# A change to a kernel

A Trainium2 kernel in raw Bass. Each change is traced through the code before it is run; then its result is given, and at the end why.

## The inputs

The reference program's inputs, by name, type and shape:

~~~text
L0_attn_a_hidden_states: float32 [2, 512, 512]
L0_attn_a_q_codes: int32 [512, 4096]
L0_attn_a_q_scales: float32 [4, 4096]
L0_attn_a_k_codes: int32 [512, 1024]
L0_attn_a_k_scales: float32 [4, 1024]
L0_attn_a_v_codes: int32 [512, 1024]
L0_attn_a_v_scales: float32 [4, 1024]
L0_attn_a_o_codes: int32 [4096, 512]
L0_attn_a_o_scales: float32 [32, 512]
L0_attn_b_Wq: float32 [512, 512]
L0_attn_b_Wk: float32 [512, 128]
L0_attn_b_Wv: float32 [512, 128]
L0_attn_b_Wo: float32 [512, 512]
L0_ffn_gate_w: float32 [8, 512]
L0_ffn_lora_A: float32 [8, 64, 512]
L0_ffn_lora_B: float32 [8, 512, 64]
~~~

## The kernel

This version passes the check below. Parts that the changes do not touch are left out, as marked.

~~~python
from contextlib import ExitStack
import numpy as np
import concourse.bass as bass
from concourse import mybir
F32 = mybir.dt.float32
F16 = mybir.dt.float16
BF16 = mybir.dt.bfloat16
I32 = mybir.dt.int32
U32 = mybir.dt.uint32
ALU = mybir.AluOpType
ACT = mybir.ActivationFunctionType
AX = mybir.AxisListType.X
P = 128
B, S, D = 2, 512, 512
TOK = B * S
NT = TOK // P
ST = S // P
KT = D // P
EPS = 1e-5
A_HEADS, KV_HEADS, A_HD = 32, 8, 128
GROUP = A_HEADS // KV_HEADS
B_HEADS, B_HD = 32, 16
# ... lines 23 to 64 left out
T_OFF = {0: 0, 1: S, 3: S + 3 * P, 2: 2 * S}
# ... lines 66 to 72 left out
SETS = 2 * KV_HEADS
BOTH = 2
SET_STEPS = ((0, 3), (0, 2), (BOTH, 1), (1, 3), (1, 2))
CTX_STEPS = SETS - 3
B_STEPS = [(_q, _c, _i) for _q in range(2) for _c, _i in SET_STEPS]
for _q in range(SETS - 1):
    B_STEPS += [(_q + 2, _c, _i) for _c, _i in SET_STEPS[:4] if _q + 2 < SETS]
    B_STEPS += [(_q - 2, "ctx", 0)] if _q >= 2 else []
    B_STEPS += [(_q + 2, _c, _i) for _c, _i in SET_STEPS[4:] if _q + 2 < SETS]
STEP_AT = {step: i for i, step in enumerate(B_STEPS)}
# ... lines 83 to 87 left out
MAX_AT = 3 * B_HD
MAX_DN, MAX_W = 2.0 ** -15, -2.0 ** 15
LOADS = 10
SPARE_LOAD = SETS * LOADS - 3
# ... lines 92 to 97 left out
def set_place(q):
    return q % KV_HEADS, q // KV_HEADS
def step_bank(at):
    return 4 - 2 * (at % 2) if at < EARLY else 2 * (at % 2)
def ctx_bank(quad):
    return KEY_BANKS[SPARE_LOAD % 3] if quad == SETS - 2 else CTX_BANK
# ... lines 104 to 109 left out
def ring_holder(kind, k, place):
    i = ring_place(kind, k) - 4
    while i >= -28:
        held, back = RING[i % 28], i < 0
        before = held[0] in ("cc", "oo")
        if place == "start":
            there = not back and held[0] == "n"
        elif place == "first":
            there = held[0] == "n" if back else not before
        elif place == "last":
            there = back or held[0] != "n"
        elif place == "tail":
# ... lines 122 to 128 left out
def build(nc, t_in, out):
    ctx = ExitStack()
    with ctx:
        def sb(name, shape, dt):
            return ctx.enter_context(nc.sbuf_tensor(name, shape, dt))
        def sem(name):
            return ctx.enter_context(nc.semaphore(name))
        banks = ctx.enter_context(nc.psum_tensor("bank", [P, 8, 512], F32))
# ... lines 137 to 144 left out
        mask_w = sb("mask_w", [P, S], BF16)
        mask_b = mask_w[:, S - P:S]
# ... lines 147 to 205 left out
        cos_a = sa("cos_a", [P, S], F32)
        sin_a = sa("sin_a", [P, S], F32)
# ... lines 208 to 213 left out
        rt1 = sa("rt1", [P, 2, S], F32)
        rt2 = sa("rt2", [P, 2, S], F32)
# ... lines 216 to 232 left out
        qt_b = sb("qt_b", [P, B_HEADS // 2, TOK], F16)
# ... lines 234 to 265 left out
        m_stack = sb("m_stack", [P, 2, 2, ST, P], F16)
        m_turned = rows
        m_rows = m_stack[:].rearrange("p k c i n -> p k c (i n)")
        def key_bank(load):
            return bank[KEY_BANKS[load % 3]]
        def a_bank(i, s):
            return (s % 2, 0) if i == 3 else A_BANK[i]
        def a_rows(i, s):
            bk, o = a_bank(i, s)
            return bank[bk][:, o:o + (i + 1) * P]
        def turned_back(i, s):
            return a_rows(i, s).rearrange("p (c n) -> p c n", n=P)[:, ::-1]
        def heads_v(v, t):
            return v[:, t, 0:KV_HEADS * B_VD].rearrange("p (h d) -> p h d", d=B_VD)[:, :, 0:B_HD]
        d_const, d_ident, d_scale, d_out = (sem(n) for n in ("d_const", "d_ident", "d_scale", "d_out"))
        d_x = [sem(f"d_x{t}") for t in range(ST)] + [sem("d_x_rest")]
        d_raw, amaxw_done, redw, invw_done = ([sem(f"{n}{i}") for i in range(2)] for n in (
            "d_raw", "amaxw_done", "redw", "invw_done"))
        w_scaled, whi_done, wlo_done = (sem(n) for n in ("w_scaled", "whi_done", "wlo_done"))
        consts, chain, amaxq_done, redq, invq_done, eight_done, act_ready, top_done = (
            sem(n) for n in ("consts", "chain", "amaxq_done", "redq", "invq_done", "eight_done", "act_ready", "top_done"))
        ln_stat, ln_rstd, xn_ready, xt_ps, xthi_done, xt_done = (sem(n) for n in (
            "ln_stat", "ln_rstd", "xn_ready", "xt_ps", "xthi_done", "xt_done"))
        d_code = {n: sem(f"d_code_{n}") for n in ("q", "kv", "o")}
        d_wscale = {n: sem(f"d_wscale_{n}") for n in ("q", "kv", "o")}
        wfull_done, d_table = sem("wfull_done"), sem("d_table")
        code_first, q3_32, first_32, first_hi, shift_ready = (
            sem(n) for n in ("code_first", "q3_32", "first_32", "first_hi", "shift_ready"))
        whi, w32_done, q_code, kv_code, o_code = (sem(n) for n in ("whi", "w32_done", "q_code", "kv_code", "o_code"))
        q_w, kv_w, o_w = sem("q_w"), sem("kv_w"), sem("o_w")
        proj_ps, proj_read, rot_ready, rothi_done, rot_done, vhi_done = (sem(n) for n in (
            "proj_ps", "proj_read", "rot_ready", "rothi_done", "rot_done", "vhi_done"))
        s_ps, smax_done, shift_done, exp_done, rsum_down, rden_done, phi_done, plo_done = (sem(n) for n in (
            "s_ps", "smax_done", "shift_done", "exp_done", "rsum_down", "rden_done", "phi_done", "plo_done"))
        d_turned, d_rows = ([sem(f"{n}{i}") for i in range(2)] for n in ("d_turned", "d_rows"))
        ctx_ps, ctxhi_done, ctx_done, o_ps, o_added = (sem(n) for n in (
            "ctx_ps", "ctxhi_done", "ctx_done", "o_ps", "o_added"))
        g_ps, dif_done, ex_done, gate_step, h_ps, h_done, hs_done, mt_ps, mthi_done, mt_done, y_ps, y_added = (
            sem(n) for n in ("g_ps", "dif_done", "ex_done", "gate_step", "h_ps", "h_done", "hs_done",
                             "mt_ps", "mthi_done", "mt_done", "y_ps", "y_added"))
        bq_ps, bkv_ps, bq_mul, bk_mul, bq_rot, bk_rot, bq_hi, bk_hi, bv_done, bq_lo, bk_lo = (
            sem(n) for n in ("bq_ps", "bkv_ps", "bq_mul", "bk_mul", "bq_rot", "bk_rot", "bq_hi", "bk_hi",
                             "bv_done", "bq_lo", "bk_lo"))
        bkept, zeros_done, stacks_set = (sem(n) for n in ("bkept", "zeros_done", "stacks_set"))
# ... lines 310 to 315 stand in the diff
                             "bctxt", "bctx_ps", "bctx"))
        def load_codes(eng, n, j):
            if n == "kv":
                for i, m in enumerate(n):
                    eng.dma_start(kvcode[:, i], t_in[f"{m}_codes"][bass.ds(j, 1)].rearrange("o p g n -> (o p) g n")
                                  ).then_inc(d_code[n], 16)
            else:
                eng.dma_start({"q": qcode, "o": ocode}[n][:],
                              t_in[f"{n}_codes"][bass.ds(j, 1)].rearrange("o p g n -> (o p) g n")
                              ).then_inc(d_code[n], 16)
        def load_scales(eng, n, j):
            if n == "kv":
                for i, m in enumerate(n):
                    eng.dma_start(kvscale[:, i].rearrange("p g n -> p (g n)"),
                                  t_in[f"{m}_scales"][bass.ds(j * 512, 512)].partition_broadcast(P)).then_inc(d_wscale[n], 16)
            else:
                eng.dma_start({"q": qscale, "o": oscale}[n][:].rearrange("p g n -> p (g n)"),
                              t_in[f"{n}_scales"][bass.ds(j * 2048, 2048)].partition_broadcast(P)).then_inc(d_wscale[n], 16)
# ... lines 334 to 339 stand in the diff
        N_CONST = 3
        @block.sync
        def _(sp):
            x_in = t_in["x"].rearrange("b s d -> (b s) d").rearrange("(t p) d -> p t d", p=P)
            sp.dma_start(scn, t_in["scales"]).then_inc(d_scale, 16)
            sp.dma_start(ident[:], t_in["ident"]).then_inc(d_ident, 16)
            for t in range(ST):
                sp.dma_start(x[:, t], x_in[:, t]).then_inc(d_x[t], 16)
            load_codes(sp, "q", 0)
            load_scales(sp, "q", 0)
            for dst, src in ((cos_a, "cos_a"), (sin_a, "sin_a"), (mask_f, "mask")):
                sp.dma_start(dst[:], t_in[src]).then_inc(d_const, 16)
            sp.dma_start(x[:, ST:NT, :], x_in[:, ST:NT, :]).then_inc(d_x[ST], 16)
            load_codes(sp, "o", 0)
            load_scales(sp, "o", 0)
            for dst, src in ((cos_b, "cos_b"), (sin_b, "sin_b")):
                sp.dma_start(dst[:], t_in[src]).then_inc(d_table, 16)
            sp.dma_start(sel_f[:], t_in["sel"]).then_inc(d_sel, 16)
            def turn_head(j, s, first):
                sp.wait_ge(plo_done, 32 * j + 4 * s + 4)
                if not (first and s < 2):
                    sp.wait_ge(ctx_ps, 8 * j + s - 1)
                sp.dma_start_transpose(p_turned[:, s % 2], p_row[:, s % 2].rearrange("p c n -> p (c n)")
                                       ).then_inc(d_turned[s % 2], 16)
            for j in range(KV_HEADS):
                for s in range(8):
                    turn_head(j, s, j == 0)
            def turn_rows(c, t):
                sp.wait_ge(xt_done, NT * c + t + 1)
                sp.dma_start_transpose(xt[:, :, :, t * P:(t + 1) * P].rearrange("p i k n -> p (i k) n"),
                                       rows[:, t % 2].rearrange("p i n -> p (i n)")).then_inc(d_rows[t % 2], 16)
            def turn_hidden(ph, t):
                place, _ = m_place(ph, t)
                sp.wait_ge(mt_done, 2 * NT * ph + t + 1)
                if t >= 3:
                    sp.wait_ge(y_ps, 2 * NT * ph + t - 2)
                elif ph:
                    sp.wait_ge(y_ps, 2 * NT * ph)
                sp.dma_start_transpose(mt[:, place].rearrange("p i (k n) -> p (i k) n", n=P),
                                       m_rows[:, t % 2].rearrange("p i n -> p (i n)")).then_inc(d_m[place], 16)
            for t in range(NT):
                turn_rows(1, t)
            for t in range(NT):
                turn_hidden(0, t)
            def turn_queries(t):
                sp.wait_ge(bq_lo, t + 1)
                sp.dma_start_transpose(qt_b[:, :, t * P:(t + 1) * P], q_stack[:, t % 2]).then_inc(d_q[t % 2], 16)
            def turn_keys(t):
                sp.wait_ge(bk_lo, t + 1)
# ... lines 389 to 429 stand in the diff
            o_out = out.rearrange("b s d -> (b s) d").rearrange("(t p) d -> p t d", p=P)
            for t in range(3):
                turn_hidden(1, t)
            for t in range(NT):
                if t + 3 < NT:
                    turn_hidden(1, t + 3)
                sp.wait_ge(y_added, NT + B * ST + t + 1)
                sp.dma_start(o_out[:, t, :], x[:, t, :]).then_inc(d_out, 16)
            sp.wait_ge(d_out, 16 * NT)
        @block.gpsimd
        def _(pool):
            pool.memset(minus_half[:], -0.5).then_inc(consts, 1)
            pool.memset(one[:], 1.0).then_inc(consts, 1)
            pool.memset(ones_q[:], 1.0).then_inc(consts, 1)
            pool.iota(iota_e[:], pattern=[[1, EXPERTS]], base=0, channel_multiplier=0,
                      allow_small_or_imprecise_dtypes=True).then_inc(consts, 1)
            pool.memset(mask_w[:, 0:S - P], 0.0).then_inc(consts, 1)
            pool.wait_ge(consts, 4)
            def ln_rsqrt(c, t):
                pool.wait_ge(ln_stat, 3 * (NT * c + t) + 3)
                pool.tensor_tensor(rstd[:, t:t + 1], mv[:, t, 1:2], minus_half[:], ALU.pow).then_inc(ln_rstd, 1)
            def dequant(n, code, scale, hi, lo):
                pool.tensor_tensor(hi, code, scale, ALU.mult).then_inc(whi, 1)
                pool.tensor_tensor(code, code, scale, ALU.mult).then_inc(w32_done, 1)
                pool.wait_ge(whi, n + 1)
                pool.wait_ge(w32_done, n + 1)
                return pool.tensor_tensor(lo, code, hi, ALU.subtract)
            def deq_kv(j, i, n):
                pool.wait_ge(kv_code, j)
                pool.wait_ge(d_wscale["kv"], 32 * j + 32)
                flat = lambda a: a[:, i].rearrange("p g n -> p (g n)")
                dequant(n, flat(kvcode_f), flat(kvscale), flat(wkv_hi), flat(wkv_lo)).then_inc(kv_w, 1)
            def deq_q(j, h, n):
                pool.wait_ge(q_code, j)
                pool.wait_ge(d_wscale["q"], 16 * j + 16)
                c = slice(h * P, (h + 1) * P)
                dequant(n, qcode_f[:, :, c], qscale[:, :, c], wq_hi[:, :, c], wq_lo[:, :, c]).then_inc(q_w, 1)
            def deq_o(j, half, g, n):
                pool.wait_ge(o_code, j + 1)
# ... lines 469 to 530 left out
            def first_place(name):
# ... lines 532 to 534 left out
                c = slice(int(name[1]) * P, (int(name[1]) + 1) * P)
# ... lines 536 to 579 left out
            def w_low(n, part, parts):
                pool.wait_ge(whi_done, WEIGHTS.index(n) + 1)
                w = W_COLS[n] // parts
                c = slice(part * w, (part + 1) * w)
# ... lines 584 to 622 left out
            w_low("b_kv", 1, 2)
            ln_rsqrt(2, 2)
            ln_rsqrt(2, 3)
            for t in range(ST, NT):
                w_low("b_o", t - ST, 4)
                ln_rsqrt(2, t)
            for t in range(NT - 2, NT):
                place, landed = m_place(0, t)
                pool.wait_ge(d_m[place], landed)
            pool.memset(m_stack[:].rearrange("p k c i n -> p (k c i n)").bitcast(F32), 0.0).then_inc(zeros_done, 1)
            twice = float(np.full(2, MAX_W, np.float16).view(np.float32)[0])
            pool.memset(q_stack[:].rearrange("p i n -> p (i n)").bitcast(F32).rearrange(
                "p (g w) -> p g w", w=B_ST // 2)[:, :, MAX_AT // 2:], 0.0).then_inc(stacks_set, 1)
            pool.memset(k_stack.rearrange("p i n -> p (i n)").bitcast(F32).rearrange(
                "p (g w) -> p g w", w=B_ST // 2)[:, :, MAX_AT // 2:], twice).then_inc(stacks_set, 1)
            def keys_low(t):
                pool.wait_ge(bk_hi, t + 1)
                st = k_stack[:, t % 2].rearrange("p (h e a d) -> p h e a d", h=KV_HEADS, e=4, a=2)
                rk = rk1[:, t % 2].rearrange("p (h d) -> p h d", d=B_HD).unsqueeze(2)
                pool.tensor_tensor(st[:, :, 0:4:2, 1], rk.broadcast_to([P, KV_HEADS, 2, B_HD]), st[:, :, 0:4:2, 0],
                                   ALU.subtract).then_inc(bk_lo, 1)
            def queries_rot(t):
                i2 = t % 2
                pool.wait_ge(bq_mul, t + 1)
                pool.tensor_tensor(rq1[:, i2], rq1[:, i2], rq2[:, i2], ALU.add).then_inc(bq_rot, 1)
            def keys_rot(t):
                i2 = t % 2
                pool.wait_ge(bk_mul, t + 1)
                pool.tensor_tensor(rk1[:, i2], rk1[:, i2], rk2[:, i2], ALU.add).then_inc(bk_rot, 1)
            def queries_low(t):
                i2 = t % 2
                pool.wait_ge(bq_hi, t + 1)
                st = q_stack[:, i2].rearrange("p (h a e d) -> p h a e d", h=B_HEADS, a=2, e=2)
                pool.tensor_tensor(st[:, :, 1, 0], rq1[:, i2].rearrange("p (h d) -> p h d", d=B_HD), st[:, :, 0, 0],
                                   ALU.subtract).then_inc(bq_lo, 1)
            def b_split(q, c):
                n = 2 * q + c
                m = smax_b[:, q % 2, c].rearrange("p f i -> p i f")
                low = low_b[:, c].rearrange("p f i -> p i f")
                term = m_stack[:, q % 2, c].rearrange("p i (f n) -> p i f n", f=2)[:, :, :, MAX_AT:MAX_AT + 2]
                pool.wait_ge(bs_read, STEP_AT[(q,) + LAST_OF[c]] + 1)
                if q >= 2:
                    pool.wait_ge(d_mturn[c], 16 * (q - 1))
                pool.tensor_tensor(low, m, max_dn[:].unsqueeze(1).broadcast_to([P, ST, 2]), ALU.mult).then_inc(bsplit, 1)
                pool.wait_ge(bsplit, 2 * n + 1)
                pool.tensor_tensor(term[..., 0], low, one[:].unsqueeze(1).broadcast_to([P, ST, 2]), ALU.mult
                                   ).then_inc(bsplit, 1)
                pool.wait_ge(bsplit, 2 * n + 2)
                pool.tensor_tensor(term[..., 1], low, term[..., 0], ALU.subtract).then_inc(bsplit_done, 1)
            def b_keep(q, kt, loads):
                pool.wait_ge(bexp, LOADS * q + loads)
                home = GROUP * ((q + 1) % 2)
                block = pt[:, home:home + GROUP, T_OFF[kt]:T_OFF[kt] + P]
                pool.affine_select(block, block, [[0, GROUP], [1, P]], ALU.is_ge, 0.0, base=0, channel_multiplier=-1).then_inc(bkept, 1)
            for t in range(NT):
                queries_rot(t)
                if t:
                    keys_low(t - 1)
                if t == NT - 1:
                    b_split(0, 1)
                keys_rot(t)
                if t == NT - 2:
                    pool.wait_ge(zeros_done, 5)
                    b_split(0, 0)
                queries_low(t)
            keys_low(NT - 1)
            b_split(1, 0)
            b_split(1, 1)
            for q in range(SETS):
                if q + 2 < SETS:
                    b_split(q + 2, 0)
                b_keep(q, 0, 6)
                b_keep(q, 1, 8)
                if q + 2 < SETS:
                    b_split(q + 2, 1)
                b_keep(q, 2, LOADS)
                b_keep(q, 3, LOADS)
            for t in range(NT):
                ln_rsqrt(3, t)
            weighted(1)
        @block.scalar
        def _(act):
            def ln_hi(c, t):
                act.wait_ge(xt_ps, NT * (c // 2) + t + 1)
                act.activation(xt_hi[:, :, t * P:(t + 1) * P],
                               bank[LN_BANK[c][t]][:].rearrange("p (k n) -> p k n", k=KT),
# ... lines 709 to 722 left out
            def first_codes(name):
# ... lines 724 to 728 left out
                else:
                    h = slice(int(name[1]) * P, (int(name[1]) + 1) * P)
# ... lines 731 to 734 left out
            def first_high(name):
# ... lines 736 to 742 left out
                else:
                    h = slice(int(name[1]) * P, (int(name[1]) + 1) * P)
# ... lines 745 to 790 left out
            def b_exps(q, which):
                home = GROUP * ((q + 1) % 2)
                for i in which:
                    if q == 1 and i == 0:
                        act.wait_ge(bq_lo, NT)
                    if q == 1 and i == 5:
                        act.wait_ge(d_q[0], 16 * HALF)
                        act.wait_ge(d_q[1], 16 * HALF)
                    act.wait_ge(bk_ps, LOADS * q + i + 1)
                    ps = key_bank(LOADS * q + i)
                    if i < 8:
                        f, part, c = i % 2, i // 2 % 2, i // 4
                        act.activation(pt[:, home + 2 * c + f, part * S:(part + 1) * S], ps, ACT.Exp,
                                       scale=c_score_b[:, 0:1]).then_inc(bexp, 1)
                    else:
                        f = i - 8
                        act.activation(pt[:, home + f:home + f + 3:2, 2 * S:TRI], ps.rearrange("p (c n) -> p c n", c=2),
                                       ACT.Exp, scale=c_score_b[:, 0:1]).then_inc(bexp, 1)
# ... lines 809 to 944 left out
            def gate_exp(ph, h):
                ts = slice(h * HALF, (h + 1) * HALF)
# ... lines 947 to 953 left out
                for t in range(3):
                    h_out(ph, t)
                    row_hi(c, 5 + t)
                h_out(ph, 3)
                gate_exp(ph, 0)
                h_out(ph, 4)
                h_out(ph, 5)
                rows_high(ph, 0)
                h_out(ph, 6)
                rows_high(ph, 1)
                gate_exp(ph, 1)
                h_out(ph, NT - 1)
                for t in range(2, NT):
                    rows_high(ph, t)
                    if ph == 0:
                        w, n = beside[t - 2]
                        w(n)
            experts(0)
            def stack_high(t):
                i2 = t % 2
                act.wait_ge(bk_mul, t + 1)
                act.activation(heads_v(bv, t), bank[6 + t % 2][:, P:2 * P].rearrange("p (h d) -> p h d", d=B_HD),
                               ACT.Copy, scale=PROJ_DN_B).then_inc(bv_done, 1)
                act.wait_ge(bq_rot, t + 1)
                if t >= 2:
                    act.wait_ge(d_q[t % 2], 16 * (t // 2))
                st = q_stack[:, i2].rearrange("p (h a e d) -> p h a e d", h=B_HEADS, a=2, e=2)
                rq = rq1[:, i2].rearrange("p (h d) -> p h d", d=B_HD).unsqueeze(2)
                act.activation(st[:, :, 0], rq.broadcast_to([P, B_HEADS, 2, B_HD]), ACT.Copy).then_inc(bq_hi, 1)
                act.wait_ge(bk_rot, t + 1)
                if t >= 2:
                    act.wait_ge(d_k[t % 2], 16 * (t // 2))
                st = k_stack[:, i2].rearrange("p (h e a d) -> p h e a d", h=KV_HEADS, e=4, a=2)
                rk = rk1[:, i2].rearrange("p (h d) -> p h d", d=B_HD).unsqueeze(2)
                act.activation(st[:, :, :, 0], rk.broadcast_to([P, KV_HEADS, 4, B_HD]), ACT.Copy).then_inc(bk_hi, 1)
            ln_hi(2, 0)
            ln_hi(2, 1)
            for t in range(NT):
                if t + 2 < NT:
# ... lines 993 to 1004 stand in the diff
            row_hi(3, 1)
            m_high(NT + ST + 2, 1.0)
            m_high(NT + ST + 3, 1.0)
            row_hi(3, 2)
            row_hi(3, 3)
            row_hi(3, 4)
            experts(1)
        @block.tensor
        def _(pe):
            def three(out_ap, a_hi, a_lo, b_hi, b_lo, k, n, stop=True):
                pe.matmul(out_ap, a_hi, b_hi, start=(k == 0), stop=False)
                pe.matmul(out_ap, a_hi, b_lo, start=False, stop=False)
                return pe.matmul(out_ap, a_lo, b_hi, start=False, stop=(stop and k == n - 1))
            def ln_t(c, t):
                pe.wait_ge(xn_ready, NT * c + t + 1)
                if t >= 2:
                    pe.wait_ge(xt_done, NT * c + t - (c > 0 or t != NT - 1))
                for k in range(KT):
                    mm = pe.transpose(bank[LN_BANK[c][t]][:, k * P:(k + 1) * P],
                                      xn[:, t % 2, k * P:(k + 1) * P], ident[:])
                mm.then_inc(xt_ps, 1)
            def keep_busy(k, n):
                for _ in range(n):
                    pe.matmul(bank[k][:, 0:S - P], mask_w[:, 0:P], mask_w[:, 0:S - P], start=True, stop=True)
            pe.wait_ge(d_ident, 16)
            pe.wait_ge(amaxq_done, 4)
            pe.transpose(bank[2][0:4, 0:P], amax_q[:], ident[:]).then_inc(redq, 1)
            pe.wait_ge(consts, 4)
            pe.wait_ge(top_done, 4)
            pe.matmul(bank[3][:, 0:4], ones_q[:], diag_q[:], start=True, stop=True).then_inc(redq, 1)
            pe.wait_ge(consts, 5)
            keep_busy(4, 12)
            for t in range(ST):
                ln_t(0, t)
                keep_busy(4, 2 if t < ST - 1 else 4)
            pe.wait_ge(xt_done, ST)
            def ring_wait(j, kind, k, place):
                held = ring_holder(kind, k, place)
                if held is None or place == "start" and (kind, k) == ("q", 1):
# ... lines 1044 to 1047 left out
                elif name in ("o", "oo"):
                    pe.wait_ge(o_added, NT * (j - back - (name == "oo")) + i + 1)
                elif name == "n":
# ... lines 1051 to 1053 left out
            def project(j, kind, s, place):
# ... lines 1055 to 1057 left out
                cols = slice(b * S, (b + 1) * S)
# ... lines 1059 to 1074 left out
                else:
                    for g in range(KT):
                        hd = slice(s % GROUP * P, (s % GROUP + 1) * P)
# ... lines 1078 to 1081 left out
            def scores(j, s, first, zeros_to=None):
# ... lines 1083 to 1089 left out
                for i in A_ORDER:
# ... lines 1091 to 1101 left out
                    qs = slice(i * P, (i + 1) * P)
# ... lines 1103 to 1107 left out
            def a_pv(j, kind, s, ring_j, place):
# ... lines 1109 to 1114 left out
                for kt in range(ST):
                    n = ST - kt
                    o_ap = o_bank[:, kt * P:S]
# ... lines 1118 to 1120 left out
                    vs = slice(kt * P, (kt + 1) * P)
# ... lines 1122 to 1125 left out
            def a_out(j, half, kind, t, ring_j, place):
# ... lines 1127 to 1131 left out
                ts = slice((t % ST) * P, (t % ST + 1) * P)
# ... lines 1133 to 1136 left out
            def tail_out(t, heads):
# ... lines 1138 to 1143 left out
                ts = slice((t % ST) * P, (t % ST + 1) * P)
# ... lines 1145 to 1267 left out
            def second(m, name, first=True, last=True):
# ... lines 1269 to 1280 left out
                for k in range(0 if first else KT // 2, KT if last else KT // 2):
                    ks = slice(k * P, (k + 1) * P)
# ... lines 1283 to 1285 left out
            def wide(out_ap, t, name, n, ks=range(KT)):
                wh = w_hi[name][:].rearrange("p (k n) -> p k n", k=KT)
                wl = w_lo[name][:].rearrange("p (k n) -> p k n", k=KT)
                ts = slice(t * P, (t + 1) * P)
# ... lines 1290 to 1318 left out
                if ph == 0:
                    pe.wait_ge(wlo_done, 9)
                for t in range(NT):
                    if ph == 0 and t == NT - 1:
                        ln_t(2, 0)
                    second(m0 + t, "lora_b")
                if ph == 0:
                    ln_t(2, 1)
            experts(0)
            def b_mask(out_at):
                for n in range(2):
                    w = B_MASK_W + n * P
                    m = B_MASK + n * P // 2
                    for f in range(2):
                        rows = slice(f * P // 2, (f + 1) * P // 2)
                        mm = pe.matmul(out_at[f][:, n * P // 2:(n + 1) * P // 2], sel[rows, w:w + P],
                                       sel[rows, m:m + P // 2], start=False, stop=(n == 1))
                return mm
            def b_scores(q, c, i):
                j, b = set_place(q)
                at = STEP_AT[q, c, i]
                if j == 0 and i == 3 and c == 0:
                    for i2 in range(2):
                        pe.wait_ge(d_q[i2], 16 * ST // 2 * (b + 1))
                        pe.wait_ge(d_k[i2], 16 * ST // 2 * (b + 1))
                if at >= 2:
                    pe.wait_ge(bs_read, at - 1)
                pieces = {1: ((0, 1, 0), (1, 1, 2 * P)), 2: ((c, 2, P), (c, 0, 0)), 3: ((c, 3, 0),)}[i]
                for pair, ti, o in pieces:
                    for f in range(2):
                        rows = slice(f * P // 2, (f + 1) * P // 2)
                        pe.matmul(bank[step_bank(at) + f][:, o:o + (ti + 1) * P],
                                  qt_b[rows, 2 * j + pair, b * S + ti * P:b * S + (ti + 1) * P],
                                  kt_b[rows, j, b * S:b * S + (ti + 1) * P], start=True, stop=False)
                    mm = b_mask([bank[step_bank(at) + f][:, o + ti * P:o + (ti + 1) * P] for f in range(2)])
                mm.then_inc(bs_ps, 1)
            def b_keys(q, step):
                j, b = set_place(q)
                load = LOADS * q + 2 * step
                heads = range(2)
# ... lines 1359 to 1366 stand in the diff
                    pieces = ((0, 2, 0), (1, 2, 2 * P))
                else:
                    c = step // 2
                    pieces = ((c, 1, 0), (c, 3, 3 * P)) if step % 2 else ((c, 0, 0),)
                for c, kt, o in pieces:
                    for f in heads:
                        rows = slice(f * P // 2, (f + 1) * P // 2)
                        mm = pe.matmul(out_at[f][:, o:o + S - kt * P], kt_b[rows, j, b * S + kt * P:b * S + (kt + 1) * P],
                                       qt_b[rows, 2 * j + c, b * S + kt * P:(b + 1) * S], start=True, stop=True)
                mm.then_inc(bk_ps, 2)
            pe.wait_ge(wlo_done, 9 + 4 + 2)
            def project_q(t, first=True, last=True):
                if first:
                    pe.wait_ge(xt_done, 2 * NT + t + 1)
                    if t >= 2:
                        pe.wait_ge(bq_mul, t - 1)
                mm = wide(bank[t % 2][:], t, "b_q", D, range(0 if first else KT // 2, KT if last else KT // 2))
                if last:
                    mm.then_inc(bq_ps, 1)
            def project_kv(t):
                if t < 2:
                    pe.wait_ge(y_added, NT - 1 + t)
                else:
                    pe.wait_ge(bv_done, t - 1)
                wide(bank[6 + t % 2][:, 0:2 * P], t, "b_kv", 2 * P).then_inc(bkv_ps, 1)
            for t in range(NT - 2):
                project_q(t)
                ln_t(2, t + 2)
                project_kv(t)
            pe.wait_ge(zeros_done, 5)
            project_q(NT - 2, last=False)
            b_scores(0, 0, 3)
            project_q(NT - 2, first=False)
            pe.wait_ge(xt_done, NT * 3)
            b_scores(0, 0, 2)
            project_kv(NT - 2)
            b_scores(0, BOTH, 1)
            project_q(NT - 1, last=False)
            b_scores(0, 1, 3)
# ... lines 1406 to 1422 left out
            def b_pv(quad, kt):
                j, b = set_place(quad)
# ... lines 1425 to 1430 left out
                w = S - kt * P
                for hh in range(GROUP):
                    rows = slice(hh * P // GROUP, (hh + 1) * P // GROUP)
                    mm = pe.matmul(bank[CTX_BANK][rows, kt * P:S], bv[:, b * ST + kt, j * B_VD:j * B_VD + P // GROUP],
# ... lines 1435 to 1438 left out
            def b_ctx_turn(quad):
# ... lines 1440 to 1445 left out
                if quad == SETS - 2:
# ... lines 1447 to 1462 left out
            for q in range(1, SETS - 2):
# ... lines 1464 to 1479 left out
            q = SETS - 2
# ... lines 1481 to 1494 left out
            q = SETS - 1
# ... lines 1496 to 1507 left out
            b_ctx_turn(SETS - 2)
            for kt in range(ST):
                b_pv(SETS - 1, kt)
            turn(NT + 3, ctx_b[:, 3], bs_read, len(B_STEPS))
            second(NT + 2, "b_o", last=False)
            b_ctx_turn(SETS - 1)
            second(NT + 2, "b_o", first=False)
            for t in range(ST, NT):
                turn(NT + t, ctx_b[:, t], bctx, SETS - CTX_STEPS)
# ... lines 1517 to 1520 left out
        def _(dve):
# ... lines 1522 to 1539 left out
            def ln_norm(c, t):
# ... lines 1541 to 1543 left out
                elif t >= 2:
# ... lines 1545 to 1608 left out
            last_head = slice(3 * P, 4 * P)
# ... lines 1610 to 1630 left out
            def a_max(j, s):
                n = 8 * j + s
                for c, i in enumerate(A_ORDER):
# ... lines 1634 to 1637 left out
                    dve.tensor_tensor_reduce(bank[bk][:, o:o + (i + 1) * P], bank[bk][:, o:o + (i + 1) * P],
                                             mask_w[:, S - (i + 1) * P:S], 1.0, LOWEST, ALU.add, ALU.max,
# ... lines 1640 to 1673 left out
            def w_factors(lot):
                c = slice(3 * lot, 3 * lot + 3)
                power_of_two(pow_w, inv_w, c, redw[lot], invw_done[lot], bank[PEAK_BANK][:, P:P + 3] if lot else pow_w[:, c],
                             4 if lot else 1)
                p = {n: pow_w[:, i:i + 1] for i, n in enumerate(WEIGHTS)}
                if lot == 0:
                    dve.tensor_tensor(c_ffn[:], p["lora_a"], p["lora_b"], ALU.mult).then_inc(chain, 1)
                    dve.tensor_scalar(c_gate[:], p["gate"], 1.0 / (X_UP * W_UP), None, ALU.mult).then_inc(chain, 1)
                    dve.wait_ge(chain, 7)
                    dve.tensor_scalar(c_ffn[:], c_ffn[:], 1.0 / (32.0 * W_UP), None, ALU.mult).then_inc(chain, 1)
                    return
                k_b = float(B_HD ** -0.5) * PROJ_DN_B ** 2 / (1024.0 * ROPE_DN_B ** 2)
                dve.tensor_tensor(c_score_b[:, 0:1], p["b_q"], p["b_kv"], ALU.mult).then_inc(chain, 1)
                dve.tensor_tensor(c_out_b[:], p["b_kv"], p["b_o"], ALU.mult).then_inc(chain, 1)
                dve.wait_ge(chain, 10)
                dve.tensor_scalar(c_out_b[:], c_out_b[:], 1.0 / (32.0 * W_UP), None, ALU.mult).then_inc(chain, 1)
                dve.tensor_scalar(c_score_b[:, 1:2], c_score_b[:, 0:1], -k_b, None, ALU.mult).then_inc(chain, 1)
                dve.wait_ge(chain, 12)
                dve.tensor_scalar(c_score_b[:, 0:1], c_score_b[:, 0:1], k_b, None, ALU.mult).then_inc(chain, 1)
            def group(j, first, last):
# ... lines 1694 to 1761 left out
                if last:
                    w_factors(0)
# ... lines 1764 to 1821 left out
            def step(ins):
# ... lines 1823 to 1827 left out
            def gate_choice(ph, h):
                ts = slice(h * HALF, (h + 1) * HALF)
                tiles = range(h * HALF, (h + 1) * HALF)
                dve.wait_ge(g_ps, NT * ph + (h + 1) * HALF)
                step(dve.tensor_copy(lg[:, ts], bank[GATE_BANK[ph][h]][:, 0:HALF * EXPERTS].rearrange(
                    "p (t e) -> p t e", t=HALF)))
                for t in tiles:
                    last = dve.max(top[:, t], lg[:, t])
                step(last)
                dve.tensor_tensor(dif[:, ts], top[:, ts, 0:TOP_K], top[:, ts, 0:1].broadcast_to(pair),
                                  ALU.subtract).then_inc(dif_done, 1)
                for t in tiles:
                    last = dve.max_index(topi[:, t], top[:, t], lg[:, t])
                step(last)
                step(dve.tensor_copy(topf[:, ts], topi[:, ts, 0:TOP_K]))
                step(dve.tensor_tensor(chosen[:, ts], iota_e[:].unsqueeze(1).unsqueeze(1).broadcast_to(all_e),
                                       topf[:, ts].unsqueeze(3).broadcast_to(all_e), ALU.is_equal))
            def gate_weights(ph, h):
                ts = slice(h * HALF, (h + 1) * HALF)
                dve.wait_ge(ex_done, 2 * ph + h + 1)
                step(dve.tensor_tensor(exs[:, ts], ex[:, ts, 0:1], ex[:, ts, 1:2], ALU.add))
                step(dve.reciprocal(exr[:, ts], exs[:, ts]))
                step(dve.tensor_tensor(wgt[:, ts], ex[:, ts], exr[:, ts].broadcast_to(pair), ALU.mult))
                step(dve.tensor_tensor(chosen[:, ts], chosen[:, ts], wgt[:, ts].unsqueeze(3).broadcast_to(all_e),
                                       ALU.mult))
                dve.tensor_tensor(wfull[:, ts], chosen[:, ts, 0], chosen[:, ts, 1], ALU.add).then_inc(wfull_done, 1)
            def m_low(m, scale):
                dve.wait_ge(mthi_done, m + 1)
                dve.scalar_tensor_tensor(out=mt_lo[:, m % 2],
                                         in0=bank[MT_BANK[m % 2]][:], scalar=scale, in1=mt_hi[:, m % 2],
                                         op0=ALU.mult, op1=ALU.subtract).then_inc(mt_done, 1)
            def rows_low(ph, t):
                dve.wait_ge(mthi_done, 2 * NT * ph + t + 1)
                dve.scalar_tensor_tensor(out=m_rows[:, t % 2, 1], in0=hs[:, t % 2], scalar=PROJ_DN_B,
                                         in1=m_rows[:, t % 2, 0], op0=ALU.mult, op1=ALU.subtract).then_inc(mt_done, 1)
            def y_add(m, t, factor):
                dve.wait_ge(y_ps, m + 1)
                dve.scalar_tensor_tensor(out=x[:, t], in0=bank[y_bank(m)][:], scalar=factor[:, 0:1], in1=x[:, t],
                                         op0=ALU.mult, op1=ALU.add).then_inc(y_added, 1)
            def y_stats(m, t, factor, after):
                y_add(m, t, factor)
                dve.wait_ge(y_added, m + 1)
                ln_stats(after, t)
            def experts(ph):
# ... lines 1872 to 1882 stand in the diff
                    if t + 3 < NT:
                        rows_low(ph, t + 3)
                    if ph:
                        y_add(m0 + t, t, c_ffn)
                        continue
                    if t == NT - 1:
                        ln_norm(2, 1)
                        ln_lo(2, 0)
                        ln_norm(2, 2)
                        ln_lo(2, 1)
                    y_stats(m0 + t, t, c_ffn, 2)
                    if t == NT - 3:
                        ln_norm(2, 0)
            experts(0)
            H2 = B_HD // 2
            def rope_products(src, o1, o2, t):
                heads = src.shape[1] // B_HD
                cs = cos_b[:, t % ST].unsqueeze(1)
                s4 = src.rearrange("p (h a d) -> p h a d", a=2, d=H2)
                v2 = o2.rearrange("p (h a d) -> p h a d", a=2, d=H2)
                for a in range(2):
                    sn = sin_b[:, t % ST, a].unsqueeze(1)
                    dve.tensor_tensor(v2[:, :, a], s4[:, :, 1 - a], sn.broadcast_to([P, heads, H2]), ALU.mult)
                return dve.tensor_tensor(o1.rearrange("p (h d) -> p h d", d=H2),
                                         src.rearrange("p (h d) -> p h d", d=H2),
                                         cs.broadcast_to([P, 2 * heads, H2]), ALU.mult)
            def b_ctx(quad):
                j, b = set_place(quad)
                step = quad < CTX_STEPS
                k = ctx_bank(quad)
                if step:
                    at = STEP_AT[quad, "ctx", 0]
                    k = step_bank(at)
                    dve.wait_ge(bs_ps, at + 1)
                else:
                    dve.wait_ge(bctx_ps, quad - CTX_STEPS + 1)
                ps = bank[k][:].rearrange("p (t h d) -> p t h d", t=ST, h=GROUP)
                dve.reciprocal(rden_b[:], ps[:, :, :, B_HD]).then_inc(brden, 1)
                dve.wait_ge(brden, quad + 1)
                dve.tensor_tensor(ctx_b[:, b * ST:(b + 1) * ST, j * GROUP * B_HD:(j + 1) * GROUP * B_HD].rearrange(
                                      "p t (h d) -> p t h d", d=B_HD),
                                  ps[:, :, :, 0:B_HD], rden_b[:].unsqueeze(3).broadcast_to([P, ST, GROUP, B_HD]),
                                  ALU.mult).then_inc(bs_read if step else bctx, 1)
            def b_max(q, c, i):
                at = STEP_AT[q, c, i]
                two = banks[:, step_bank(at):step_bank(at) + 2]
# ... lines 1929 to 1931 left out
                if i == 2:
                    dve.tensor_reduce(smax_b[:, q % 2, c, :, 2], two[:, :, P:4 * P], AX, ALU.max)
                    last = dve.tensor_reduce(smax_b[:, q % 2, c, :, 0], two[:, :, 0:P], AX, ALU.max)
                elif i == 1:
                    last = dve.tensor_reduce(smax_b[:, q % 2, :, :, 1].rearrange("p c f -> p f c"),
                                             two.rearrange("p f (c n) -> p f c n", c=2), AX, ALU.max)
                else:
                    last = dve.tensor_reduce(smax_b[:, q % 2, c, :, i], two, AX, ALU.max)
# ... lines 1940 to 1976 left out
            for q in range(SETS + 2):
                ahead2 = q + 2 < SETS
# ... lines 1979 to 1985 left out
                if q == SETS - 2:
# ... lines 1987 to 1989 left out
                if q == SETS - 1:
                    out_add(1)
                    m_both(NT + 2)
                if q == SETS:
                    dve.wait_ge(bexp, LOADS * SETS)
# ... lines 1995 to 2020 left out
def constants():
    pos = np.arange(S, dtype=np.float32)
# ... lines 2023 to 2050 left out
def kernel(**inputs):
# ... lines 2052 to 2084 left out
    out = nc.dram_tensor("out", (B, S, D), F32, kind="ExternalOutput").ap()
# ... lines 2086 to 2088 left out
~~~

## The check

Each version is built for the chip and then run in the instruction-level simulator with its race detector on. The run must end, and the outputs must be finite and agree with the reference within bounds. A version can fail by a data race, a semaphore race, a deadlock, NaN or inf, wrong values, a read of memory that it has not written, or a refusal by the build. The simulator fills memory that was never written with NaN and refuses most reads of bytes that still belong to an earlier tile.

## Change 1, to the kernel above

~~~diff
--- before.py
+++ after.py
@@ -310,6 +310,7 @@
         d_mturn = [sem(f"d_mturn{c}") for c in range(2)]
         d_m = [sem(f"d_m{i}") for i in range(3)]
         d_mrows = [[sem(f"d_mrows{c}{i}") for i in range(2)] for c in range(2)]
+        d_mset = [sem(f"d_mset{i}") for i in range(2)]
         d_q, d_k = ([sem(f"{n}{i}") for i in range(2)] for n in ("d_q", "d_k"))
         d_sel, bs_ps, bs_read, bsplit, bsplit_done, bk_ps, bexp, brden, bctxt_ps, bctxt, bctx_ps, bctx = (
             sem(n) for n in ("d_sel", "bs_ps", "bs_read", "bsplit", "bsplit_done", "bk_ps", "bexp", "brden", "bctxt_ps",
@@ -334,6 +335,13 @@
         def m_place(ph, t):
             n = NT * ph + t
             return n % 3, 16 * (n // 3 + 1)
+        def place_max(eng, q, c):
+            j, b = set_place(q)
+            eng.wait_ge(d_mturn[c], 16 * (q + 1))
+            for f in range(2):
+                two = slice(f * P // 2 + MAX_AT, f * P // 2 + MAX_AT + 2)
+                eng.dma_start(qt_b[two, 2 * j + c, b * S:(b + 1) * S], m_turned[two, q % 2, c]
+                              ).then_inc(d_mrows[c][q], 16)
         def rows_landed(c, t):
             return 16 * (HALF * (c // 2) + t // 2 + 1)
         block = ctx.enter_context(nc.Block())
@@ -389,41 +397,37 @@
                 sp.dma_start_transpose(kt_b[:, :, t * P:(t + 1) * P], k_stack[:, t % 2]).then_inc(d_k[t % 2], 16)
             def turn_max(q, c):
                 sp.wait_ge(bsplit_done, 2 * q + c + 1)
-                if q >= 2:
-                    sp.wait_ge(d_mrows[c][q % 2], 32 * (q // 2))
+                if q >= 4:
+                    sp.wait_ge(d_mset[q % 2], 32 * (q // 2 - 1))
+                elif q >= 2:
+                    sp.wait_ge(d_mrows[c][q % 2], 32)
                 sp.dma_start_transpose(m_turned[:, q % 2, c].rearrange("p (i n) -> p i n", n=P),
                                        m_stack[:, q % 2, c].rearrange("p i n -> p (i n)")).then_inc(d_mturn[c], 16)
-            def place_max(q, c):
+            def place_set(q):
                 j, b = set_place(q)
-                sp.wait_ge(d_mturn[c], 16 * (q + 1))
+                for c in range(2):
+                    sp.wait_ge(d_mturn[c], 16 * (q + 1))
                 for f in range(2):
                     two = slice(f * P // 2 + MAX_AT, f * P // 2 + MAX_AT + 2)
-                    sp.dma_start(qt_b[two, 2 * j + c, b * S:(b + 1) * S], m_turned[two, q % 2, c]
-                                 ).then_inc(d_mrows[c][q % 2], 16)
+                    sp.dma_start(qt_b[two, 2 * j:2 * j + 2, b * S:(b + 1) * S], m_turned[two, q % 2]
+                                 ).then_inc(d_mset[q % 2], 16)
             sp.wait_ge(stacks_set, 2)
             for t in range(NT - 2):
                 turn_queries(t)
                 turn_keys(t)
             turn_max(0, 0)
-            place_max(0, 0)
+            place_max(sp, 0, 0)
             turn_max(0, 1)
-            place_max(0, 1)
+            turn_queries(NT - 2)
             turn_max(1, 0)
-            turn_queries(NT - 2)
-            place_max(1, 0)
+            place_max(sp, 1, 0)
             turn_max(1, 1)
             turn_queries(NT - 1)
-            place_max(1, 1)
-            turn_max(2, 0)
-            turn_max(2, 1)
-            place_max(2, 0)
-            place_max(2, 1)
-            for q in range(3, SETS):
+            for q in range(2, SETS):
                 turn_max(q, 0)
                 turn_max(q, 1)
-                place_max(q, 0)
-                place_max(q, 1)
-                if q < 5:
+                place_set(q)
+                if 3 <= q < 5:
                     turn_keys(NT - 5 + q)
             for t in range(NT):
                 turn_rows(3, t)
@@ -993,12 +997,18 @@
                     ln_hi(2, t + 2)
                 stack_high(t)
             for q in range(SETS + 2):
-                if q < SETS:
+                if q == 0:
+                    b_exps(q, range(2))
+                    place_max(act, q, 1)
+                    b_exps(q, range(2, LOADS - 2))
+                elif q < SETS:
                     b_exps(q, range(LOADS - 2))
                 if 1 <= q <= SETS:
                     b_ctx_out(q - 1)
                 if q < SETS:
                     b_exps(q, range(LOADS - 2, LOADS))
+                if q == 0:
+                    place_max(act, 1, 1)
             row_hi(3, 0)
             m_high(NT + ST, 1.0)
             m_high(NT + ST + 1, 1.0)
@@ -1359,8 +1369,10 @@
                 out_at = [key_bank(load + f) for f in heads]
                 if load >= 2:
                     pe.wait_ge(bexp, load - 1)
-                if step in (0, 2):
-                    pe.wait_ge(d_mrows[step // 2][q % 2], 32 * (q // 2 + 1))
+                if q < 2 and step in (0, 2):
+                    pe.wait_ge(d_mrows[step // 2][q], 32)
+                elif step == 0:
+                    pe.wait_ge(d_mset[q % 2], 32 * (q // 2))
                 if load == 0:
                     pe.wait_ge(bs_read, EARLY)
                 if step == 4:
@@ -1872,11 +1884,11 @@
                 m0 = ph * 2 * NT
                 gate_choice(ph, 0)
                 gate_weights(ph, 0)
-                if ph == 0:
-                    w_factors(1)
                 rows_low(ph, 0)
                 rows_low(ph, 1)
                 gate_choice(ph, 1)
+                if ph == 0:
+                    w_factors(1)
                 gate_weights(ph, 1)
                 rows_low(ph, 2)
                 for t in range(NT):
~~~

### Trace

1. Hunks in order.
- Two semaphores `d_mset[0..1]` are added.
- `place_max(eng, q, c)` moves out of the sync block. It waits `d_mturn[c]`, copies from `m_turned[two, q % 2, c]` into `qt_b`, and increments `d_mrows[c][q]`.
- On sync, `turn_max` waits on `d_mset` for q >= 4 and on `d_mrows` for q = 2, 3. `place_set(q)` joins both pairs in one copy per `f`. `place_max` of (0,1) and (1,1) leaves this queue.
- On scalar, `place_max(act, 0, 1)` stands after two exps of set 0, and `place_max(act, 1, 1)` after all ten.
- On tensor, `b_keys` waits `d_mrows[step // 2][q]` for q < 2 and `d_mset[q % 2]` after that.
- On vector, `w_factors(1)` moves behind `gate_choice(0, 1)`.

2. Shapes of `place_set`. The turn writes `rows[:, t % 2]` with axes i and n, and `m_turned` is `rows`. `m_turned[two, q % 2]` is 2 partitions by 2 (c) by 512. `qt_b[two, 2*j:2*j+2, b*S:(b+1)*S]` is also 2 by 2 by 512, F16. The partition stays in dim 0 on both sides and the last dim is contiguous. Sources are covered by both turns, because `for c in range(2): sp.wait_ge(d_mturn[c], 16 * (q + 1))` precedes the copies. The operand is legal.

3. Counts of `d_mset`. Set q adds two increments of 16, that is 32.
- Parity 0 starts at q = 2: 32 after set 2, 64 after set 4, 224 after set 14. The tensor wait `32 * (q // 2)` gives 32, 64 and 224.
- Parity 1 starts at q = 3: 32 after set 3 and 224 after set 15. The wait gives 32 and 224.
- `turn_max(4)` waits 32 * (2 - 1) = 32, which is set 2 landed. `turn_max(14)` waits 32 * 6 = 192, which is set 12.
Each is a full total. `place_set(q + 2)` follows `turn_max(q + 2)` on sync, so the next 32 cannot start before the earlier total has been seen. These counts hold.

4. Is the WAR on `m_turned` covered for q = 2 and 3? `turn_max(2, c)` waits `d_mrows[c][0]` >= 32, and `turn_max(3, c)` waits `d_mrows[c][1]` >= 32. Each total is reached by the two copies of `place_max(0, c)` or `place_max(1, c)`. Covered, including the copies issued from scalar.

5. Can the scalar waits hang? `place_max(act, 0, 1)` needs `turn_max(0, 1)`, which needs `bsplit_done` >= 2. That pool work comes from scores of set 0, ahead of the keys. The exps 0 and 1 in front need `b_keys(0, 0)`, which needs `d_mrows[0][0]` from sync. `place_max(act, 1, 1)` needs `turn_max(1, 1)` and `bsplit_done` >= 4, which on pool come before every `b_keep`. Sync's `turn_max(3, 1)` then waits for that scalar copy, and the ten exps in front of it belong to set 0. No cycle appears in the printed lines.

6. `d_mturn[c]` is one counter per c, raised 16 by each turn. Before the change, sync itself waited for turn (q, c) in `place_max(q, c)` before issuing turn (q+1, c). Which waits leave with the moved blocks? For c = 1, sync now issues
`turn_max(0, 1)`, `turn_queries(NT - 2)`, `turn_max(1, 0)`, `place_max(sp, 1, 0)`, `turn_max(1, 1)`.
The only `d_mturn` waits before `turn_max(1, 1)` are `place_max(sp, 0, 0)` and `place_max(sp, 1, 0)`, both on `d_mturn[0]`. The wait `d_mturn[1]` >= 16 is now on scalar, inside `place_max(act, 0, 1)`.

7. May `turn_max(1, 1)` be in flight while scalar waits for 16? Its own waits are `bsplit_done` >= 4 alone, since q < 2 takes neither branch. `b_split(1, 1)` reads `smax_b` after `bs_read`. Its line `if q >= 2: pool.wait_ge(d_mturn[c], ...)` does not apply, and it writes another half of `m_stack`. An order could come through the tensor queue, if `b_scores(1, 1, 2)` stood behind `b_keys(0, 2)`. That key load waits `d_mrows[1][0]`. Lines 1406 to 1422 and 1447 to 1462, which place these calls, are left out.

8. Does the common sync queue order the two turns? The Trainium skill's DMA page states that completion is not FIFO per issuing engine. It adds that a wait on a semaphore shared by two DMAs in flight can be filled by early engine completions of the second. So partial increments of turn (1, 1) could make up part of the 16 if it were issued while turn (0, 1) has not fully landed.

9. The same question one set later: scalar's `place_max(act, 1, 1)` waits `d_mturn[1]` >= 32 after all ten exps of set 0. Sync issues `turn_max(2, 1)` once `d_mrows[1][0]` >= 32 and `bsplit_done` >= 6. The first shows only that turn (0, 1) landed. `b_split(2, 1)` on pool waits `d_mturn[1]` >= 16 * (2 - 1) = 16, again only turn (0, 1). Pool runs it after `b_keep(0, 1)`, that is after `bexp` >= 8, and ahead of `b_keep(0, 2)`.
No printed wait for `d_mturn[1]` >= 32 stands before `turn_max(2, 1)`: `turn_max(1, 1)` is followed by `turn_queries(NT - 1)`, `turn_max(2, 0)`, `turn_max(2, 1)`, and `place_set(2)` waits only afterwards. So turns (1, 1) and (2, 1) can be open together while scalar waits for 32.
From set 2 on, `place_set(q)` waits on sync before `turn_max(q + 1, 1)`, so later trips are sound.

10. If scalar's wait passes early, its copies read `m_turned[two, 0 or 1, 1]` while the transpose may still be writing there. That makes the data consequence a race as well, but the loose wait on `d_mturn[1]` is the source and comes first.

11. Overlap in `qt_b`: `turn_queries(6)` and `(7)` write token columns 768 to 1023. Sets 0 and 1 have b = 0, columns 0 to 511. Disjoint. Tiles 0 to 3 have landed before any max exists, by the `d_q` waits at `i == 3 and c == 0` in `b_scores`. For set 8 (b = 1) the same waits ask 64 on each `d_q`.

12. `w_factors(1)`. It keeps its place among the `chain` increments as printed, and `gate_step` is a separate counter. It reads `bank[PEAK_BANK][:, P:P + 3]` later than before. Who next writes that bank lies in lines left out, so nothing is concluded there. On scalar the jobs `beside[t - 2]` come after `gate_exp(ph, 1)`, which needs only `gate_choice(0, 1)`. No cycle is visible.

13. Weighing. The counts of `d_mset`, the shapes and the scalar placement hold. The fault is the lost serialisation of turns on `d_mturn[1]`: the waits for 16 and 32 went to another engine, while sync issues the next turn on the same semaphore. Hidden tensor order could cover one pair, less likely both. The forecast is a semaphore race, reported at a wait on `d_mturn[1]` for 16 or 32.

Verdict before the run: it fails with a semaphore race (chance of passing: 17 in 100).

### Result

The version failed with a semaphore race.

~~~text
SemaphoreRace: SP (I-344) increments semaphore 205:d_mturn1 from 32 to 48 and is not ordered after Activation (I-2548)'s wait for it >= 32, which can be met by SP (I-336) (incremented it to 32) and also by this update: on hardware the wait may pass after either.
~~~

## Trying a fix

Step 9 found it: I-336 is `turn_max(1, 1)`, raising `d_mturn1` to 32, I-344 is `turn_max(2, 1)`, and I-2548 is the wait in `place_max(act, 1, 1)`. Sync must see the preceding turn land before issuing another; a wait in `turn_max` also covers step 7's pair.

~~~diff
--- before.py
+++ after.py
@@ -398,4 +398,6 @@
             def turn_max(q, c):
                 sp.wait_ge(bsplit_done, 2 * q + c + 1)
+                if q:
+                    sp.wait_ge(d_mturn[c], 16 * q)
                 if q >= 4:
                     sp.wait_ge(d_mset[q % 2], 32 * (q // 2 - 1))
~~~

Turn (q, c) is now ordered after all 16 * q increments before it, so it cannot help meet scalar's waits for 16 and 32 or the pool's wait for 16 * (q - 1). Sync waits only for transposes it issued earlier, so no cycle is added; from set 3 on the wait repeats one in `place_set`. The joined copies and scalar placement stay. The remaining risk is a fault the message hid, for instance around the moved `w_factors(1)` and `PEAK_BANK`, whose users are partly left out. Chance of passing: 82 in 100.

The patched version passed the check.

The run confirms that with each turn held until the preceding turn of its `c` has landed, the check passes; the patched version was not run on a chip. The patch cures the fault. It gives up any overlap of turn (1, 1) with turn (2, 1); for the turns of c = 0, and from set 3 on, it repeats waits that sync already has. The text before the run says that sync must see the preceding turn land; that is stricter than the rule, since ordering the next turn after scalar's wait would satisfy it too. Separate semaphores for the turns of the first two sets, with the waits on them adjusted, should also serve.

## Why change 1 failed

The rule is that an increment which a `>=` wait did not count is safe when it is ordered after the wait or after the increments that the wait counted. The message states the failing case, and the Trainium skill's DMA page agrees: with two DMAs in flight on one semaphore, early engine completions of the later one can fill the earlier one's count. Before the change, sync's own wait in `place_max(q, c)` supplied that order. On a chip scalar could copy `m_turned` before the turn has landed (not run).

The trace in hindsight. The forecast was right, and step 9 decided it. One detail is false: step 2 says that the turn writes `rows[:, t % 2]`, but `turn_rows` reads it as the source and writes `xt`. The axes i and n, and so the shapes, still hold. Step 7 rested on left-out lines 1406 to 1422 and 1447 to 1462, and step 12 left the next writer of `PEAK_BANK` open. The patched version keeps `w_factors(1)` where the change put it, so that doubt closes for the check. Step 10's data consequence is removed with its cause.

To carry over. When a wait on a shared semaphore is moved to another engine, check whether every increment that the wait does not count is still ordered after the wait, or after the increments that it counts.
